# A change to a kernel

A Trainium2 kernel in Tile for eight cores. Each change is traced through the code before it is run; then its result is given, and at the end why.

## The inputs

From the reference program:

~~~python
kernel_name = 'mk_early_fusion_d1_tok_img1024_r4_79979d'
~~~

The reference program's inputs, by name, type and shape, before any split over the cores:

~~~text
x: bfloat16 [16, 3, 96, 96]
txt: bfloat16 [16, 77, 256]
L0_tok_W: bfloat16 [768, 256]
L0_tok_b: bfloat16 [256]
L0_tok_cls_token: bfloat16 [1, 1, 256]
L0_tok_pos_embedding: bfloat16 [1, 37, 256]
L0_tok_gamma: bfloat16 [256]
L0_tok_beta: bfloat16 [256]
L0_attn_W_dq: bfloat16 [128, 256]
L0_attn_W_uq: bfloat16 [256, 128]
L0_attn_W_dkv: bfloat16 [128, 256]
L0_attn_W_uk: bfloat16 [256, 128]
L0_attn_W_uv: bfloat16 [256, 128]
L0_attn_W_o: bfloat16 [256, 256]
L0_ffn_w_gate: bfloat16 [1024, 256]
L0_ffn_w_up: bfloat16 [1024, 256]
L0_ffn_w_down: bfloat16 [256, 1024]
~~~

## The kernel

This version passes the check below.

~~~python
from contextlib import ExitStack
import ml_dtypes
import numpy as np
import concourse.bass as bass
import concourse.tile as tile
from concourse import mybir
from concourse.libnrt import (
    PhysicalAddress,
    get_dma_mask_from_physical,
    logical_to_physical_core_id,
)
F32 = mybir.dt.float32
BF = mybir.dt.bfloat16
HF = mybir.dt.float16
ALU = mybir.AluOpType
ACT = mybir.ActivationFunctionType
AX = mybir.AxisListType
T = 114
E = 256
NH = 16
MAGIC = 1536.0
GROUPS = [list(range(8))]
CORE8 = ("core_a", "core_b", "hbm")
def input_shard_spec():
    return {
        "x": (CORE8, None, None, None),
        "txt": (CORE8, None, None),
        "L0_ffn_w_gate": (CORE8, None),
        "L0_ffn_w_up": (CORE8, None),
        "L0_ffn_w_down": (None, CORE8),
    }
NC_ = 128 + 5 * T
def _positions():
    p0 = np.arange(T)
    p1 = p0.copy()
    p1[:64] = np.arange(64) + 37
    p1[64:101] = np.arange(37)
    return p1, p0
def _consts():
    c = np.zeros((128, NC_), np.float32)
    c[:, :128] = np.eye(128)
    for b, pos in enumerate(_positions()):
        ok = pos[None, :] <= pos[:, None]
        m = np.where(ok, 0.0, -1e30)
        o = 128 + T + 2 * T * b
        c[:T, o : o + T] = m
        c[:T, o + T : o + 2 * T] = m.T
    o = 128
    for i in range(36):
        for r in (1 + i, 65 + i):
            c[i + 1, o + r] = 1
            c[37, o + r] = 1
    for r in (0, 64):
        c[0, o + r] = 1
        c[38, o + r] = 1
    return c.astype(ml_dtypes.bfloat16)
def kernel(tc, ins, outs):
    nc = tc.nc
    out = outs[0]
    W = ins["L0_tok_W"]
    cst_dram = nc.inline_tensor(_consts(), name="cst")
    ET = mybir.EngineType
    with (
        ExitStack() as stack,
        tc.sbuf_pool(name="sb", bufs=1) as sb,
        tc.psum_pool(name="pa", bufs=1) as pa,
    ):
        S = [pa.tile([128, 512], F32, name="S%d" % i) for i in range(4)]
        Q = [pa.tile([128, 512], F32, name="Q%d" % i) for i in range(2)]
        G = [pa.tile([128, 512], F32, name="G%d" % i) for i in range(2)]
        def st_(shape, dt, name):
            return sb.tile(shape, dt, name=name)
        def mm(out, lhsT, rhs, start=True, stop=True):
            nc.tensor.matmul(out, lhsT, rhs, start=start, stop=stop, skip_group_check=True)
        manual = stack.enter_context(ExitStack())
        manual.enter_context(tc.manual_schedule(engines={ET.PE, ET.Activation, ET.DVE, ET.Pool, ET.SP}))
        warm = st_([128, 512], BF, "warm")
        nc.vector.memset(warm[:], 0.0)
        xr = st_([72, 768], BF, "xr")
        nc.sync.dma_start(out=xr[:], in_=ins["x"].rearrange("b c (r p) w -> (b c r) (p w)", p=8))
        cst = st_([128, NC_], BF, "cst")
        nc.scalar.dma_start(out=cst[:, 0 : 128 + T], in_=cst_dram[:, 0 : 128 + T])
        wt = st_([128, 6, E], BF, "wt")
        Wv = W.rearrange("(n q) e -> q n e", q=128)
        nc.sync.dma_start(out=wt[:, 0:3, :], in_=Wv[:, 0:3, :])
        nc.sync.dma_start(out=wt[:, 3:6, :], in_=Wv[:, 3:6, :])
        pbc = st_([39, E], BF, "pbc")
        nc.scalar.dma_start(out=pbc[0:37, :], in_=ins["L0_tok_pos_embedding"][0, :, :])
        nc.gpsimd.dma_start(out=pbc[37:38, :], in_=ins["L0_tok_b"][:].unsqueeze(0))
        nc.gpsimd.dma_start(out=pbc[38:39, :], in_=ins["L0_tok_cls_token"][0, :, :])
        gam = st_([T, E], BF, "gam")
        nc.gpsimd.dma_start(out=gam[:], in_=ins["L0_tok_gamma"][:].partition_broadcast(T))
        tx = st_([T, 2, E], BF, "tx")
        beta = ins["L0_tok_beta"][:]
        txt = ins["txt"]
        fw = st_([128, 3, E], BF, "fw")
        nc.gpsimd.dma_start(out=tx[64:101, 0, :], in_=beta.partition_broadcast(37))
        nc.gpsimd.dma_start(out=fw[:, 0, :], in_=ins["L0_ffn_w_gate"][:, :])
        nc.gpsimd.dma_start(out=tx[0:37, 1, :], in_=beta.partition_broadcast(37))
        nc.gpsimd.dma_start(out=fw[:, 1, :], in_=ins["L0_ffn_w_up"][:, :])
        nc.gpsimd.dma_start(
            out=fw[:, 2, :].rearrange("p (a i) -> p a i", a=2),
            in_=ins["L0_ffn_w_down"].rearrange("(a p) i -> p a i", p=128),
        )
        wuq = st_([128, 2, 128], BF, "wuq")
        nc.sync.dma_start(out=wuq[:], in_=ins["L0_attn_W_uq"].rearrange("(a p) l -> p a l", p=128))
        wdq = st_([128, E], BF, "wdq")
        nc.sync.dma_start(out=wdq[:], in_=ins["L0_attn_W_dq"][:, :])
        nc.scalar.dma_start(out=tx[0:64, 0, :], in_=txt[1, 0:64, :])
        nc.scalar.dma_start(out=tx[37:T, 1, :], in_=txt[0, :, :])
        nc.sync.dma_start(out=tx[101:T, 0, :], in_=txt[1, 64:77, :])
        wuk = st_([128, 2, 128], BF, "wuk")
        nc.sync.dma_start(out=wuk[:], in_=ins["L0_attn_W_uk"].rearrange("(a p) l -> p a l", p=128))
        wdkv = st_([128, E], BF, "wdkv")
        nc.sync.dma_start(out=wdkv[:], in_=ins["L0_attn_W_dkv"][:, :])
        wo = st_([128, 2, E], BF, "wo")
        nc.sync.dma_start(out=wo[:], in_=ins["L0_attn_W_o"].rearrange("(a p) j -> p a j", p=128))
        nc.sync.dma_start(out=cst[:, 128 + T :], in_=cst_dram[:, 128 + T :])
        wuv = st_([128, 2, 128], BF, "wuv")
        nc.gpsimd.dma_start(out=wuv[:], in_=ins["L0_attn_W_uv"].rearrange("(a p) l -> p a l", p=128))
        nc.scalar.preload_act_table_set("natural_log_exp_and_others")
        ident = cst[:, 0:128]
        sel = cst[0:39, 128 : 128 + T]
        o = 128 + T
        maskq = [cst[0:T, o + 2 * T * b : o + 2 * T * b + T] for b in range(2)]
        maskt = [cst[0:T, o + 2 * T * b + T : o + 2 * T * b + 2 * T] for b in range(2)]
        eps = st_([128, 1], F32, "eps")
        nc.vector.memset(eps[:], 1e-5)
        neghalf = st_([128, 1], F32, "neghalf")
        nc.vector.memset(neghalf[:], -0.5)
        onesf = st_([128, 128], F32, "onesf")
        nc.vector.memset(onesf[:], 1.0)
        mq = st_([128, 2, NH, 32], HF, "mq")
        mk = st_([128, 2, NH, 32], HF, "mk")
        xT = st_([128, 12, 37], BF, "xT")
        nc.vector.memset(xT[:, :, 0:1], 0.0)
        nc.vector.memset(mq[:], 0.0)
        nc.vector.memset(mk[:], 0.0)
        negm = [st_([T, NH, 32], BF, "negm%d" % b) for b in range(2)]
        va = [st_([T, NH, 17], HF, "va%d" % b) for b in range(2)]
        for b in range(2):
            nc.vector.memset(negm[b][:], 0.0)
            nc.vector.memset(va[b][:, :, 16:17], 1.0)
        tall = st_([128, 8, 3], F32, "tall")
        wall = [st_([128, 8, E], BF, "wall%d" % t) for t in range(3)]
        oall = st_([T, 8, E], BF, "oall")
        onear = st_([T, 4, E], BF, "onear")
        ofar = st_([T, 8, E], BF, "ofar")
        own = (oall, onear)
        cc = stack.enter_context(
            tc.collective(replica_groups=GROUPS, shared_outs=[t[:] for t in (tall, *wall, oall, onear, ofar)], sems=7)
        )
        fill = Q[0]
        def fillers(n, cols=512):
            for _ in range(n):
                mm(fill[:, 0:cols], warm[:, 0:128], warm[:, 0:cols])
        def fillers2(n, bank):
            for _ in range(n):
                mm(bank[:], warm[:, 0:128], warm[:])
        fillers(5)
        xr2 = st_([72, 6, 8, 16], BF, "xr2")
        nc.vector.tensor_copy(out=xr2[:], in_=xr[:].rearrange("q (p v s) -> q v p s", p=8, v=6))
        for v in range(6):
            mm(
                S[v // 3][:, 72 * (v % 3) : 72 * (v % 3) + 72], xr2[:, v].rearrange("q p s -> q (p s)"),
                ident[0:72, 0:72].rearrange("p (r h) -> p h r", h=2),
            )
        fillers(1)
        for k in range(2):
            nc.vector.tensor_copy(
                out=xT[:, :, 1:].rearrange("p q (r v) -> p q r v", v=6)[:, :, :, 3 * k : 3 * k + 3],
                in_=S[k][:, 0:216].rearrange("p (v q r) -> p q r v", v=3, r=6),
            )
        mm(S[2][0:T, 0:E], sel, pbc[:], True, False)
        for n in range(6):
            c, hf = n // 2, n % 2
            for b in range(2):
                mm(
                    S[2][64 * b : 64 * b + 37, 0:E], xT[:, 6 * hf + 3 * b + c, :],
                    wt[:, n, :], False, n == 5,
                )
        bsel = st_([T, 2], F32, "bsel")
        for b in range(2):
            nc.vector.tensor_reduce(
                out=bsel[:, b : b + 1], in_=ident[0:T, 64 - 64 * b : 101 - 64 * b], axis=AX.X, op=ALU.add
            )
        nc.vector.tensor_scalar(
            out=bsel[:], in0=bsel[:], scalar1=1e4, scalar2=1e4, op0=ALU.mult, op1=ALU.subtract
        )
        kone = st_([128, 1], F32, "kone")
        nc.vector.tensor_reduce(
            out=kone[:], in_=ident.rearrange("p (i r) -> p i r", r=32)[:, :, 16:17], axis=AX.XY, op=ALU.add
        )
        identh = st_([128, 128], HF, "identh")
        nc.vector.tensor_copy(out=identh[:], in_=ident)
        part = st_([128, 3], F32, "part")
        def absum(i):
            nc.vector.tensor_reduce(
                out=part[:, i : i + 1], in_=fw[:, i, :], axis=AX.X, op=ALU.add, apply_absolute_value=True
            )
        absum(0)
        wuqT = st_([128, E], BF, "wuqT")
        pu_ = G[0]
        for a in range(2):
            mm(pu_[:, 128 * a : 128 * a + 128], wuq[:, a, :], ident)
        nc.scalar.copy(out=wuqT[:], in_=pu_[:, 0:E])
        fillers(1)
        pB = G[1]
        mqT = st_([128, 2, E], HF, "mqT")
        for jb in range(2):
            mm(pB[:, 256 * jb : 256 * jb + 256], wuqT[:, 128 * jb : 128 * jb + 128], wdq[:])
        pA = G[0]
        for cb in range(2):
            mm(pA[:, 256 * cb : 256 * cb + 256], wdq[:, 128 * cb : 128 * cb + 128], wuqT[:])
        wT = st_([128, 3, E], BF, "wT")
        pfw = Q[1]
        def fw_t(i):
            for a in range(2):
                mm(
                    pfw[:, 256 * (i % 2) + 128 * a : 256 * (i % 2) + 128 * a + 128],
                    fw[:, i, 128 * a : 128 * a + 128], ident,
                )
        fillers(1)
        fw_t(0)
        fw_t(1)
        fillers(1)
        h = st_([T, 2, E], F32, "h")
        st0 = st_([T, 6], F32, "st0")
        nc.vector.bn_stats(out=st0[:], in_=S[2][0:T, 0:E])
        mv0 = st_([T, 2], F32, "mv0")
        nc.vector.bn_aggr(out=mv0[:], in_=st0[:])
        t0 = st_([T, E], F32, "t0")
        nc.vector.scalar_tensor_tensor(
            out=t0[:], in0=S[2][0:T, 0:E], scalar=mv0[:, 0:1], in1=gam[:], op0=ALU.subtract, op1=ALU.mult
        )
        rb = st_([T, 2], F32, "rb")
        ln0 = st_([T, 1], F32, "ln0")
        nc.scalar.activation(out=ln0[:], in_=mv0[:, 1:2], func=ACT.Ln, bias=eps[0:T, :])
        def rstd0(b):
            nc.scalar.activation(
                out=rb[:, b : b + 1], in_=ln0[:], func=ACT.Exp, scale=-0.5, bias=bsel[:, b : b + 1]
            )
        rstd0(0)
        nc.scalar.copy(out=mqT[:].rearrange("p k e -> p (k e)"), in_=pB[:])
        rstd0(1)
        x1 = [st_([T, E], HF, "x1%d" % b) for b in range(2)]
        m1 = [st_([T, 2], F32, "m1%d" % b) for b in range(2)]
        s1 = [st_([T, 6], F32, "s1%d" % b) for b in range(2)]
        r1, ln1 = [None, None], [None, None]
        x1T = [st_([128, 2, T], HF, "x1T%d" % b) for b in range(2)]
        def blend(b):
            nc.vector.scalar_tensor_tensor(
                out=h[:, b, :], in0=t0[:], scalar=rb[:, b : b + 1], in1=tx[:, b, :], op0=ALU.mult, op1=ALU.add
            )
        def stats(b):
            nc.vector.bn_stats(out=s1[b][:], in_=h[:, b, :])
            nc.vector.bn_aggr(out=m1[b][:], in_=s1[b][:])
        def rstd1(b):
            ln1[b] = st_([T, 1], F32, "ln1%d" % b)
            r1[b] = st_([T, 1], F32, "r1%d" % b)
            nc.scalar.activation(out=ln1[b][:], in_=m1[b][:, 1:2], func=ACT.Ln, bias=eps[0:T, :])
        def rstd1_exp(b):
            nc.scalar.activation(out=r1[b][:], in_=ln1[b][:], func=ACT.Exp, scale=-0.5)
        def normed(b):
            nc.vector.tensor_scalar(
                out=x1[b][:], in0=h[:, b, :], scalar1=m1[b][:, 0:1], scalar2=r1[b][:], op0=ALU.subtract, op1=ALU.mult
            )
        def x1t(b):
            px = (S[0], G[1])[b]
            for a in range(2):
                mm(px[:, a * T : a * T + T], x1[b][:, 128 * a : 128 * a + 128], identh[0:T, 0:T])
            return px
        def x1_evac(b, px):
            eng = (nc.vector.tensor_copy, nc.scalar.copy)[b]
            eng(out=x1T[b][:].rearrange("p a t -> p (a t)"), in_=px[:, 0 : 2 * T])
        woT = st_([128, 2, E], BF, "woT")
        keffT = st_([128, E], HF, "keffT")
        for kc in range(2):
            for a in range(2):
                mm(
                    S[0][:, 256 * kc + 128 * a : 256 * kc + 128 * a + 128],
                    wo[:, a, 128 * kc : 128 * kc + 128], ident,
                )
        for jb in range(2):
            mm(S[3][:, 0:E], wuk[:, jb, :], mqT[:, jb, :], jb == 0, jb == 1)
        nc.scalar.copy(out=woT[:].rearrange("p k e -> p (k e)"), in_=S[0][:])
        blend(0)
        stats(0)
        rstd1(0)
        rstd1_exp(0)
        nc.scalar.copy(out=keffT[:], in_=S[3][:, 0:E])
        nc.scalar.mul(out=mq[:, :, :, 0:16], in_=pA[:].rearrange("p (k h d) -> p k h d", k=2, d=16), mul=0.25)
        absum(1)
        absum(2)
        def mask(i, m):
            mask_bank(S[i], m)
        def mask_bank(bank, m):
            mm(bank[0:T, 0 : 4 * T], ident[0:T, 0:T], m.unsqueeze(1).to_broadcast([T, 4, T]), True, False)
        mask(1, maskq[0])
        veff = st_([128, E], HF, "veff")
        mv = st_([128, 2, E], HF, "mv")
        for jb in range(2):
            mm(Q[0][:, 0:E], wuv[:, jb, :], woT[:, jb, :], jb == 0, jb == 1)
        normed(0)
        px0 = x1t(0)
        nc.scalar.copy(out=veff[:], in_=Q[0][:, 0:E])
        pD = G[1]
        for cb in range(2):
            mm(pD[:, 256 * cb : 256 * cb + 256], wdkv[:, 128 * cb : 128 * cb + 128], keffT[:])
        mm(S[3][:, 0:3], onesf[:], part[:])
        nc.scalar.copy(out=mk[:, :, :, 0:16], in_=pD[:].rearrange("p (k h d) -> p k h d", k=2, d=16))
        tot = st_([128, 3], F32, "tot")
        nc.scalar.copy(out=tot[:], in_=S[3][:, 0:3])
        inc = cc.remote_dma_broadcast_einops(tall[:], tot[:], remote_sem=cc.sems[0], repeat="R p f -> S p R f")
        cc.wait_inc(cc.sems[0], inc, acquire=[tall[:]])
        for cb in range(2):
            mm(S[2][:, 256 * cb : 256 * cb + 256], wdkv[:, 128 * cb : 128 * cb + 128], veff[:])
        blend(1)
        x1_evac(0, px0)
        qT = [st_([128, 4 * T], HF, "qT%d" % b) for b in range(2)]
        q2 = [st_([128, 4 * T], HF, "q2%d" % b) for b in range(2)]
        kT = [st_([128, 4 * T], HF, "kT%d" % b) for b in range(2)]
        pq, pk = Q, G
        def project(b, m, p):
            for c in range(4):
                for kc in range(2):
                    mm(
                        p[:, c * T : c * T + T], m[:, kc, 4 * c : 4 * c + 4, :].rearrange("p h d -> p (h d)"),
                        x1T[b][:, kc, :], c == 0 and kc == 0, kc == 1,
                    )
        def q_evac(b):
            nc.scalar.copy(out=qT[b][:], in_=pq[b][:, 0 : 4 * T])
        def k_evac(b):
            o, i = kT[b][:], pk[b][:, 0 : 4 * T]
            if b == 0:
                nc.vector.tensor_scalar(out=o, in0=i, scalar1=kone[:], scalar2=None, op0=ALU.add)
            else:
                nc.scalar.activation(out=o, in_=i, func=ACT.Identity, bias=kone[:])
        pv = (G[0], Q[0])
        def vv(b):
            for kc in range(2):
                mm(pv[b][0:T, 0:E], x1T[b][:, kc, :], mv[:, kc, :], kc == 0, kc == 1)
        def va_evac(b):
            nc.scalar.copy(
                out=va[b][:, :, 0:16], in_=pv[b][0:T, 0:E].rearrange("p (h d) -> p h d", d=16)
            )
        def scores(banks, lhs, rhs):
            for c in range(4):
                ct = slice(c * T, c * T + T)
                for i, bank in banks:
                    r = slice(32 * i, 32 * i + 32)
                    mm(bank[0:T, ct], lhs[r, ct], rhs[r, ct], False, c == 3)
        def row_max(b, i, bank):
            nc.vector.tensor_reduce(
                out=negm[b][:].rearrange("p (c i) r -> p c i r", i=4)[:, :, i, 16],
                in_=bank[0:T, 0 : 4 * T].rearrange("p (c k) -> p c k", c=4),
                axis=AX.X, op=ALU.max, negate=True,
            )
        def sub_max(b):
            for c in range(4):
                mm(
                    pq[b][:, c * T : c * T + T], negm[b][:, 4 * c : 4 * c + 4, :].rearrange("p h r -> p (h r)"),
                    ident[0:T, 0:T], False, True,
                )
            (nc.scalar.copy, nc.vector.tensor_copy)[b](out=q2[b][:], in_=pq[b][:, 0 : 4 * T])
        ex = [st_([T, 4, 4 * T], BF, "ex%d" % b) for b in range(2)]
        py = (G[0], Q[1])
        def expo(b, i, bank):
            nc.scalar.activation(out=ex[b][:, i, :], in_=bank[0:T, 0 : 4 * T], func=ACT.Exp)
        def pvmm(b, ii):
            for i in ii:
                for c in range(4):
                    hh = 4 * c + i
                    mm(py[b][0:T, 17 * hh : 17 * hh + 17], ex[b][:, i, c * T : c * T + T], va[b][:, hh, :])
        def weight_stats():
            nc.gpsimd.tensor_tensor(out=ws4[:], in0=tall[:, 0:4, :], in1=tall[:, 4:8, :], op=ALU.add)
            nc.gpsimd.tensor_tensor(out=ws2[:], in0=ws4[:, 0:2, :], in1=ws4[:, 2:4, :], op=ALU.add)
            nc.gpsimd.tensor_tensor(out=wmean[:], in0=ws2[:, 0, :], in1=ws2[:, 1, :], op=ALU.add)
            nc.gpsimd.tensor_scalar(
                out=wmean[:], in0=wmean[:], scalar1=1.0 / (1024 * 256), scalar2=1e-5, op0=ALU.mult, op1=ALU.max
            )
            for k in range(2):
                nc.gpsimd.tensor_scalar(
                    out=thr[:, k, :], in0=wmean[:], scalar1=0.5 - k, scalar2=1.0, op0=ALU.mult, op1=ALU.mult
                )
        ws4 = st_([128, 4, 3], F32, "ws4")
        ws2 = st_([128, 2, 3], F32, "ws2")
        wmean = st_([128, 3], F32, "wmean")
        thr = st_([128, 2, 3], F32, "thr")
        sgn = st_([128, 2, 3, E], BF, "sgn")
        tern = [st_([128, E], BF, "tern%d" % t) for t in range(3)]
        def ternary(eng, i):
            for k in range(2):
                eng.tensor_scalar(
                    out=sgn[:, k, i, :], in0=wT[:, i, :], scalar1=thr[:, k, i : i + 1], scalar2=None,
                    op0=(ALU.is_gt, ALU.is_lt)[k],
                )
            eng.tensor_tensor(out=tern[i][:], in0=sgn[:, 0, i, :], in1=sgn[:, 1, i, :], op=ALU.subtract)
        def share(i):
            inc = cc.remote_dma_broadcast_einops(
                wall[i][:], tern[i][:], remote_sem=cc.sems[1 + i], repeat="R p f -> S p R f"
            )
            cc.wait_inc(cc.sems[1 + i], inc, acquire=[wall[i][:]])
        project(0, mq, pq[0])
        project(0, mk, pk[0])
        stats(1)
        rstd1(1)
        nc.vector.tensor_copy(out=wT[:, 0:2, :], in_=pfw[:].rearrange("p (i e) -> p i e", i=2))
        rstd1_exp(1)
        nc.scalar.copy(out=mv[:].rearrange("p k e -> p (k e)"), in_=S[2][:])
        q_evac(0)
        normed(1)
        mask(3, maskq[0])
        mask(0, maskq[0])
        px1 = x1t(1)
        x1_evac(1, px1)
        k_evac(0)
        mask(2, maskq[0])
        weight_stats()
        for a in range(2):
            mm(Q[1][:, 128 * a : 128 * a + 128], fw[:, 2, 128 * a : 128 * a + 128], ident)
        nc.scalar.copy(out=wT[:, 2, :], in_=Q[1][:, 0:E])
        for i in range(3):
            ternary(nc.gpsimd, i)
            share(i)
        scores([(i, S[i]) for i in range(4)], qT[0], kT[0])
        project(1, mk, pk[1])
        k_evac(1)
        project(1, mq, pq[1])
        q_evac(1)
        for i in range(4):
            row_max(0, i, S[i])
        vv(0)
        va_evac(0)
        first = (S[0], S[1], G[1], S[2])
        for bank in first:
            mask_bank(bank, maskq[1])
        scores(list(enumerate(first)), qT[1], kT[1])
        sub_max(0)
        for i in range(4):
            row_max(1, i, first[i])
        second = (S[3], G[0], S[0], S[1])
        for bank in second[:3]:
            mask_bank(bank, maskt[0])
        vv(1)
        va_evac(1)
        mask_bank(second[3], maskt[0])
        scores(list(enumerate(second)), kT[0], q2[0])
        for i in range(4):
            expo(0, i, second[i])
        third = (Q[0], G[1], S[2], S[3])
        mask_bank(Q[0], maskt[1])
        mask_bank(G[1], maskt[1])
        sub_max(1)
        mask_bank(S[2], maskt[1])
        mask_bank(S[3], maskt[1])
        pvmm(0, (0, 1))
        scores(list(enumerate(third)), kT[1], q2[1])
        for i in range(4):
            expo(1, i, third[i])
        pvmm(0, (2, 3))
        fillers2(2, S[1])
        pvmm(1, (0, 1))
        fillers2(1, S[1])
        pvmm(1, (2,))
        fillers2(1, S[1])
        pvmm(1, (3,))
        h1 = [st_([T, E], F32, "h1%d" % b) for b in range(2)]
        xqT = [st_([128, 2, T], BF, "xqT%d" % b) for b in range(2)]
        sg = [st_([T, 3], F32, "sg%d" % b) for b in range(2)]
        sl = [st_([T, 2, 512], F32, "sl%d" % b) for b in range(2)]
        z = [st_([T, 1024], F32, "z%d" % b) for b in range(2)]
        zq = [st_([T, 2, 512], HF, "zq%d" % b) for b in range(2)]
        zT = [st_([128, 8, T], BF, "zT%d" % b) for b in range(2)]
        def small(n, name):
            return st_([T, n], F32, name)
        xqs = [None, None]
        dsq = st_([T, E], BF, "dsq")
        pyv, rs, hs, m2, r2, d, am, qs, qr, sx, ama, rc, qz, sz, sd = ([None, None] for _ in range(15))
        def alloc(b):
            n = "%d" % b
            pyv[b] = py[b][0:T, 0 : 17 * NH].rearrange("p (h d) -> p h d", d=17)
            rs[b] = small(NH, "rs" + n)
            hs[b], m2[b] = small(1, "hs" + n), small(1, "m2" + n)
            for one, w, nm in (
                (r2, 1, "r2"), (am, 1, "am"), (qs, 1, "qs"), (qr, 1, "qr"), (sx, 1, "sx"), (ama, 1, "ama"),
                (rc, 1, "rc"), (qz, 1, "qz"), (sz, 1, "sz"), (sd, 1, "sd"), (d, E, "d"),
            ):
                one[b] = small(w, nm + n)
            xqs[b] = st_([T, E], HF, "xq" + n)
        def head_sum(b):
            nc.vector.reciprocal(out=rs[b][:], in_=pyv[b][:, :, 16])
        def head_norm(b):
            nc.vector.tensor_tensor(
                out=h1[b][:].rearrange("p (h d) -> p h d", d=16), in0=pyv[b][:, :, 0:16],
                in1=rs[b][:].unsqueeze(2).to_broadcast([T, NH, 16]), op=ALU.mult,
            )
        def resid2(b):
            nc.vector.tensor_tensor_reduce(
                out=h1[b][:], in0=h1[b][:], in1=h[:, b, :], scale=1.0, scalar=0.0,
                op0=ALU.add, op1=ALU.add, accum_out=hs[b][:],
            )
        def center2(b):
            nc.vector.tensor_scalar(
                out=d[b][:], in0=h1[b][:], scalar1=256.0, scalar2=hs[b][:], op0=ALU.mult, op1=ALU.subtract
            )
        def var2(b):
            nc.scalar.activation(
                out=dsq[:], in_=d[b][:], func=ACT.Square, scale=1.0 / 4096, accum_out=m2[b][:]
            )
        def rstd2(b):
            nc.gpsimd.tensor_scalar(
                out=r2[b][:], in0=m2[b][:], scalar1=1e-5, scalar2=65536e-10, op0=ALU.add, op1=ALU.mult
            )
            nc.gpsimd.tensor_tensor(out=r2[b][:], in0=r2[b][:], in1=neghalf[0:T], op=ALU.pow)
        def amax2(b):
            nc.vector.tensor_reduce(out=am[b][:], in_=d[b][:], axis=AX.X, op=ALU.max, apply_absolute_value=True)
        def qscale2(b):
            nc.vector.reciprocal(out=qs[b][:], in_=am[b][:])
            nc.vector.tensor_scalar(
                out=qr[b][:], in0=qs[b][:], scalar1=1.0 / (256e-5 * 1e-5 ** 0.5), scalar2=127.0,
                op0=ALU.min, op1=ALU.mult,
            )
        def quant2(b):
            nc.vector.tensor_scalar(
                out=xqs[b][:], in0=d[b][:], scalar1=qr[b][:], scalar2=MAGIC, op0=ALU.mult, op1=ALU.add
            )
        def dequant2(b):
            nc.gpsimd.tensor_scalar(
                out=sx[b][:], in0=am[b][:], scalar1=r2[b][:], scalar2=1.0, op0=ALU.mult, op1=ALU.max
            )
            nc.gpsimd.tensor_scalar(
                out=sg[b][:], in0=wmean[0:T, :], scalar1=sx[b][:], scalar2=1e-5 / 127.0, op0=ALU.mult, op1=ALU.mult
            )
        pxq = [None, None]
        def xq_t(b):
            pxq[b] = G[b]
            for a in range(2):
                mm(pxq[b][:, a * T : a * T + T], xqs[b][:, 128 * a : 128 * a + 128], identh[0:T, 0:T])
        def xq_evac(b):
            nc.scalar.activation(
                out=xqT[b][:].rearrange("p a t -> p (a t)"), in_=pxq[b][:, 0 : 2 * T], func=ACT.Copy, bias=-MAGIC
            )
        def ffn_in(b, hf, t):
            for kc in range(2):
                mm(
                    S[2 * hf + t][0:T, :], xqT[b][:, kc, :],
                    wall[t][:, 4 * hf : 4 * hf + 4, 128 * kc : 128 * kc + 128], kc == 0, kc == 1,
                )
        def silu(b, hf):
            nc.scalar.activation(
                out=sl[b][:, hf, :], in_=S[2 * hf][0:T, :], func=ACT.Silu, scale=sg[b][:, 0:1]
            )
        def zmul(b, hf):
            nc.vector.scalar_tensor_tensor(
                out=z[b][:, 512 * hf : 512 * hf + 512], in0=S[2 * hf + 1][0:T, :], scalar=sg[b][:, 1:2], in1=sl[b][:, hf, :],
                op0=ALU.mult, op1=ALU.mult,
            )
        uu = st_([T, 512], F32, "uu")
        def zmul_pool(b, hf):
            nc.scalar.activation(out=uu[:], in_=S[2 * hf + 1][0:T, :], func=ACT.Copy, scale=sg[b][:, 1:2])
            nc.gpsimd.tensor_tensor(
                out=z[b][:, 512 * hf : 512 * hf + 512], in0=uu[:], in1=sl[b][:, hf, :], op=ALU.mult
            )
        def zmax(b):
            nc.vector.tensor_reduce(
                out=ama[b][:], in_=z[b][:], axis=AX.X, op=ALU.max, apply_absolute_value=True
            )
        def zscale(b):
            nc.vector.reciprocal(out=rc[b][:], in_=ama[b][:])
            nc.vector.tensor_scalar(
                out=qz[b][:], in0=rc[b][:], scalar1=1e5, scalar2=127.0, op0=ALU.min, op1=ALU.mult
            )
            nc.gpsimd.tensor_scalar(
                out=sz[b][:], in0=ama[b][:], scalar1=1e-5, scalar2=1.0 / 127.0, op0=ALU.max, op1=ALU.mult
            )
            nc.gpsimd.tensor_tensor(out=sd[b][:], in0=sz[b][:], in1=wmean[0:T, 2:3], op=ALU.mult)
        parts = [slice(0, 144), slice(144, E)]
        def zquant(b):
            zo = zq[b][:].rearrange("p h f -> p (h f)")
            def on_act(lo, hi):
                nc.scalar.activation(
                    out=zo[:, lo:hi], in_=z[b][:, lo:hi], func=ACT.Copy, scale=qz[b][:], bias=MAGIC
                )
            def on(eng, lo, hi):
                eng.tensor_scalar(
                    out=zo[:, lo:hi], in0=z[b][:, lo:hi], scalar1=qz[b][:], scalar2=MAGIC, op0=ALU.mult, op1=ALU.add
                )
            if b == 0:
                on_act(0, 512)
                on_act(512, 1024)
            else:
                on(nc.vector, 0, 320)
                on(nc.gpsimd, 320, 512)
                on_act(512, 1024)
                for cols in parts:
                    result(0, cols)
        zbanks = (Q[0], Q[1], S[0], S[1])
        zorder = ((0, 1, 2, 3), (0, 2, 3, 1))
        def zq_t(b):
            for i in zorder[b]:
                for j in range(2):
                    a = 2 * i + j
                    mm(
                        zbanks[i][:, j * T : j * T + T], zq[b][:, a // 4, 128 * (a % 4) : 128 * (a % 4) + 128],
                        identh[0:T, 0:T],
                    )
        def z_evac(b, i):
            o = zT[b][:, 2 * i : 2 * i + 2, :].rearrange("p a t -> p (a t)")
            p = zbanks[i][:, 0 : 2 * T]
            if b == 1 and i == 3:
                nc.vector.tensor_scalar(out=o, in0=p, scalar1=-MAGIC, scalar2=None, op0=ALU.add)
            else:
                nc.scalar.activation(out=o, in_=p, func=ACT.Copy, bias=-MAGIC)
        pd = [None, None]
        def down(b, cols=slice(0, E)):
            pd[b] = G[b if cols.start == 0 else 0]
            n = cols.stop - cols.start
            order = [2 * i + j for i in zorder[b] for j in range(2)]
            for a in order:
                mm(pd[b][0:T, 0:n], zT[b][:, a, :], wall[2][:, a, cols], a == order[0], a == order[-1])
        def result(b, cols):
            nc.vector.scalar_tensor_tensor(
                out=own[b][:, 0, cols], in0=pd[b][0:T, cols] if b == 0 else pd[b][0:T, 0 : cols.stop - cols.start], scalar=sd[b][:],
                in1=h1[b][:, cols], op0=ALU.mult, op1=ALU.add,
            )
        alloc(0)
        alloc(1)
        head_sum(0)
        head_norm(0)
        resid2(0)
        center2(0)
        var2(0)
        nc.scalar.preload_act_table(ACT.Silu)
        rstd2(0)
        amax2(0)
        qscale2(0)
        head_sum(1)
        dequant2(0)
        quant2(0)
        fillers2(4, Q[0])
        xq_t(0)
        head_norm(1)
        fillers2(2, Q[0])
        xq_evac(0)
        ffn_in(0, 0, 0)
        resid2(1)
        center2(1)
        var2(1)
        rstd2(1)
        amax2(1)
        qscale2(1)
        dequant2(1)
        quant2(1)
        silu(0, 0)
        ffn_in(0, 1, 0)
        silu(0, 1)
        ffn_in(0, 0, 1)
        xq_t(1)
        xq_evac(1)
        ffn_in(0, 1, 1)
        zmul(0, 0)
        zmul(0, 1)
        zmax(0)
        ffn_in(1, 0, 0)
        silu(1, 0)
        ffn_in(1, 0, 1)
        zmul_pool(1, 0)
        ffn_in(1, 1, 0)
        silu(1, 1)
        ffn_in(1, 1, 1)
        zscale(0)
        zmul(1, 1)
        zquant(0)
        fillers2(3, G[1])
        zq_t(0)
        for i in zorder[0]:
            z_evac(0, i)
        zmax(1)
        down(0)
        zscale(1)
        zquant(1)
        fillers2(1, G[1])
        zq_t(1)
        for i in zorder[1]:
            z_evac(1, i)
        halves = [slice(0, 144), slice(144, E)]
        for cols in halves:
            down(1, cols)
            result(1, cols)
        for arm in tc.SwitchCoreId([ET.Pool, ET.SP, ET.Activation], n=256):
            rank, node = arm.logical % 8, arm.node_id_4
            root = logical_to_physical_core_id(arm.logical - rank, node, trn_type="TRN2")
            to = PhysicalAddress.from_phys(root, node_id=node)
            near = [
                logical_to_physical_core_id(arm.logical - rank + r, node, trn_type="TRN2") for r in range(8)
            ]
            masks = [get_dma_mask_from_physical(p, root) for p in near]
            assert all((m == masks[0]) == (r < 4) for r, m in enumerate(masks))
            from_near = sum(bin(m).count("1") for m in masks[1:4])
            from_far = sum(bin(m).count("1") for m in masks[4:])
            def to_root(b, cols, dst, sem):
                cc.remote_dma(
                    dst[:, rank, cols], own[b][:, 0, cols], remote_sem=cc.sems[sem],
                    pid=to.pnc, routing_id=to.rid, dma_engine_mask=masks[rank],
                )
            def to_all(b, cols, dst, sem):
                cc.remote_dma_broadcast_einops(
                    dst[:, :, cols], own[b][:, 0, cols], remote_sem=cc.sems[sem], repeat="R p f -> S p R f"
                )
            if rank:
                to_root(0, parts[0], oall, 4)
                to_all(0, parts[1], oall, 4)
            if 0 < rank < 4:
                for cols in halves:
                    to_root(1, cols, onear, 5)
            if rank >= 4:
                to_root(1, slice(0, 64), ofar, 6)
                to_all(1, slice(64, 144), ofar, 6)
                to_all(1, halves[1], ofar, 6)
            here = rank == 0
            cc.wait_inc(cc.sems[4], 14 + here * (from_near + from_far), acquire=[oall[:, 1:8]])
            if here:
                cc.wait_inc(cc.sems[5], 2 * from_near, acquire=[onear[:, 1:4]])
            cc.wait_inc(cc.sems[6], 16 + here * from_far, acquire=[ofar[:]])
            if rank == 0:
                first, last = (out.rearrange("(r b) t e -> b t r e", b=2)[i] for i in (1, 0))
                for eng, ranks in ((nc.gpsimd, slice(0, 1)), (nc.sync, slice(1, 8))):
                    eng.dma_start(out=first[37:101, ranks], in_=oall[0:64, ranks])
                    eng.dma_start(out=first[0:37, ranks], in_=oall[64:101, ranks])
                    eng.dma_start(out=first[101:T, ranks], in_=oall[101:T, ranks])
                nc.gpsimd.dma_start(out=last[:, 0], in_=onear[:, 0])
                nc.sync.dma_start(out=last[:, 1:4], in_=onear[:, 1:4])
                nc.scalar.dma_start(out=last[:, 4:8], in_=ofar[:, 4:8])
~~~

## The check

Each version is built for the chip and then run in the instruction-level simulator with its race detector on. The run must end, and the outputs must be finite and agree with the reference within bounds. A version can fail by a data race, a semaphore race, a deadlock, NaN or inf, wrong values, a read of memory that it has not written, or a refusal by the build. The simulator fills memory that was never written with NaN and refuses most reads of bytes that still belong to an earlier tile. Tile gives a tile its slot at its first write; tiles of one tag take their slots in the order in which the code first writes them, while other ready work may be reordered; a deadlock over slots is found when the kernel is built. The race detector takes semaphore waits and drains, with what follows from them, as order. Queue order serves between TensorE's matmuls and transposes, except in the row-tile case below; on another engine it does not order a compute instruction's write after an earlier compute instruction's read, whatever the distance. It also counts as data races, when nothing orders them, two engines on one PSUM bank and 32-partition quadrant, reads included; two matmuls from different row tiles of one tiling mode into one bank and quadrant; and two Pool instructions in which different Q7 cores both read or both write the same 16 partitions, the cores being counted from each operand's start partition. A wait on an engine's compute instruction covers its earlier compute instructions. Most reads of SBUF or PSUM bytes last written under another tensor's name are refused, padding included.

## Change 1, to the kernel above

~~~diff
--- before.py
+++ after.py
@@ -336,12 +336,12 @@
                 nc.vector.tensor_scalar(out=o, in0=i, scalar1=kone[:], scalar2=None, op0=ALU.add)
             else:
                 nc.scalar.activation(out=o, in_=i, func=ACT.Identity, bias=kone[:])
-        pv = (G[0], Q[0])
+        pv = (G[0], S[1])
         def vv(b):
             for kc in range(2):
                 mm(pv[b][0:T, 0:E], x1T[b][:, kc, :], mv[:, kc, :], kc == 0, kc == 1)
         def va_evac(b):
-            nc.scalar.copy(
+            (nc.scalar.copy, nc.vector.tensor_copy)[b](
                 out=va[b][:, :, 0:16], in_=pv[b][0:T, 0:E].rearrange("p (h d) -> p h d", d=16)
             )
         def scores(banks, lhs, rhs):
@@ -439,31 +439,29 @@
         sub_max(0)
         for i in range(4):
             row_max(1, i, first[i])
-        second = (S[3], G[0], S[0], S[1])
-        for bank in second[:3]:
+        second = (S[3], G[0], S[0], Q[0])
+        for bank in second:
             mask_bank(bank, maskt[0])
+        scores(list(enumerate(second)), kT[0], q2[0])
         vv(1)
         va_evac(1)
-        mask_bank(second[3], maskt[0])
-        scores(list(enumerate(second)), kT[0], q2[0])
         for i in range(4):
             expo(0, i, second[i])
-        third = (Q[0], G[1], S[2], S[3])
-        mask_bank(Q[0], maskt[1])
+        third = (G[1], S[2], S[3], S[1])
         mask_bank(G[1], maskt[1])
         sub_max(1)
-        mask_bank(S[2], maskt[1])
-        mask_bank(S[3], maskt[1])
+        for bank in third[1:]:
+            mask_bank(bank, maskt[1])
         pvmm(0, (0, 1))
         scores(list(enumerate(third)), kT[1], q2[1])
         for i in range(4):
             expo(1, i, third[i])
         pvmm(0, (2, 3))
-        fillers2(2, S[1])
+        fillers2(2, Q[0])
         pvmm(1, (0, 1))
-        fillers2(1, S[1])
+        fillers2(1, Q[0])
         pvmm(1, (2,))
-        fillers2(1, S[1])
+        fillers2(1, Q[0])
         pvmm(1, (3,))
         h1 = [st_([T, E], F32, "h1%d" % b) for b in range(2)]
         xqT = [st_([128, 2, T], BF, "xqT%d" % b) for b in range(2)]
@@ -634,8 +632,8 @@
         nc.scalar.preload_act_table(ACT.Silu)
         rstd2(0)
         amax2(0)
+        head_sum(1)
         qscale2(0)
-        head_sum(1)
         dequant2(0)
         quant2(0)
         fillers2(4, Q[0])
~~~

### Trace

1. The diff by hunk.
 - `pv` moves the second value projection from `Q[0]` to `S[1]`.
 - `va_evac(1)` moves from ScalarE to VectorE.
 - `second` swaps `S[1]` for `Q[0]`, and `scores(... kT[0], q2[0])` now precedes `vv(1)`/`va_evac(1)`.
 - `third` becomes `(G[1], S[2], S[3], S[1])`, so each score index i meets another bank; three masks follow `sub_max(1)`.
 - Four `fillers2` matmuls go to `Q[0]` rather than `S[1]`.
 - `head_sum(1)` moves ahead of `qscale2(0)`.
 No semaphore, tag or SBUF size changes.

2. `Q[0]` up to the new mask. `project(0, mq, pq[0])` opens it with one start at c=0, kc=0; the other columns have clear bits, are overwritten at kc=0 and added to at kc=1. `q_evac(0)` reads it. `sub_max(0)` then adds with start False on columns 0:456. Does anything start a matmul in `Q[0]` between these? `x1t(1)` uses `G[1]`, the third weight transpose uses `Q[1]`, `project(1, ...)` uses `G[1]` and `Q[1]`, `vv(0)` uses `G[0]`, and the masks of `first` use S0, S1, G1, S2. None does, so the sum is intact.

3. The new `mask_bank(Q[0], maskt[0])` starts the bank and overwrites 0:456 on partitions 0:114. Could it destroy the sum before `q2[0]` is taken? `sub_max(0)` ends with `(nc.scalar.copy, nc.vector.tensor_copy)[b](out=q2[b][:], in_=pq[b][:, 0 : 4 * T])`, written earlier in the code. The mask write is a write after that read on one PSUM tile, for which Tile generates the wait. The mask therefore lands after the copy. `scores` needs `q2[0]` anyway, so no cycle is added.

4. The four banks of `second` with indices 0..3. S3 (i=0) last held `scores` of batch 0 with i=3, read by `row_max(0, 3, S[3])`; G0 (i=1) held `vv(0)`, read by `va_evac(0)`; S0 (i=2) held `first[0]`, read by `row_max(1, 0, ...)`; Q0 (i=3) was closed in step 3. Each mask follows such a read. First trip: c=0 puts row tiles 0, 32, 64, 96 into S3, G0, S0, Q0. Last trip c=3 repeats these with columns 342:456. Within a bank the row tile is constant in this `scores` call, so two row tiles of this call never meet in one bank. The masks contract over 114 rows and are queue-ordered before; the scores accumulate because the mask set every bit in 0:456 on all four quadrants.

5. `vv(1)` in `S[1]`. S1 holds `first[1]`, scores of batch 1, i=1. Is it still needed? Its only reader is `row_max(1, 1, first[1])`, which stands before `vv(1)`. So `vv(1)` waits on VectorE, and row tile 32 in S1 is complete because `row_max` waited on it. `kc == 0` starts the bank, columns 0:256; kc=1 adds. Inputs `x1T[1]` and `mv` were written by `x1_evac(1, px1)` and the ScalarE copy of `S[2]`, long before.

6. `va_evac(1)` on VectorE: input fp32 PSUM, one PSUM input, output fp16 in SBUF with 16 of every 17 columns. The Trainium skill allows VectorE PSUM reads, and the narrow-write problem concerns only PSUM outputs, while `va[1]` is in SBUF. Column 16 comes from `nc.vector.memset(va[b][:, :, 16:17], 1.0)`. The sole reader, `pvmm(1, ...)`, is later and gets a wait on VectorE instead of ScalarE.

7. Can the new engine orders form a cycle? PE: `sub_max(0)`, masks, scores(second), `vv(1)`, mask G1, `sub_max(1)`, masks S2, S3, S1, `pvmm(0,(0,1))`, scores(third). VectorE: `row_max(1, 0..3)`, `va_evac(1)`, `q2[1]` copy. ScalarE: `va_evac(0)`, `q2[0]` copy, `expo(0, 0..3)`, `expo(1, 0..3)`. PE scores(second) waits for the `q2[0]` copy, which needs only `sub_max(0)`. `vv(1)` needs `row_max(1,1)`, already fed by scores(first). `va_evac(1)` needs `vv(1)`; `q2[1]` needs `sub_max(1)`, which needs `row_max(1, 3)` and not `va_evac(1)`. The S1 mask needs `va_evac(1)`, and the S3 mask needs `expo(0,0)`, which needs only scores(second). Every wait points backwards.

8. `third`: G1 (i=0) follows `row_max(1,2)`; S2 (i=1) follows `row_max(1,3)`; S3 (i=2) follows `expo(0, 0, S[3])`; S1 (i=3) follows `va_evac(1)`. S1 was last used by full-row `vv(1)`, whose bits cover 0:256; the mask starts the bank again and writes 0:456, so stale `first[1]` columns 256:456 are overwritten. Does the index permutation matter? `scores` and `expo(1, i, third[i])` both use the same enumeration, and `ex[1][:, i]` goes by i, not by bank.

9. `sub_max(1)` adds onto `Q[1]`, whose last start is `project(1, mq, pq[1])`; no changed line writes Q1 before it. `pvmm(1)` writes `py[1] = Q[1]` after the `q2[1]` read on VectorE, which scores(third) already requires.

10. Fillers in `Q[0]`. The first two follow `pvmm(0, (2, 3))`, which needs `expo(0, 3, Q[0])`; that same read is the last reader of Q0, and Tile orders the 512-column overwrite after it. The fillers' results are not read. Later `fillers2(4, Q[0])` and `zq_t(0)` are on the same queue; `zq_t` starts every block it writes and `z_evac` reads just 0:228. `warm` is memset at the top.

11. S1 after the change: `expo(1, 3, S[1])` is its reader, and `ffn_in(0, 0, 1)` is the next writer with start at kc=0, so it waits on ScalarE. S0's next writer, `ffn_in(0, 0, 0)`, follows `expo(0, 2, S[0])`. S2 and S3 in `ffn_in(0, 1, ...)` follow `expo(1, 1)` and `expo(1, 2)`. Do fillers in S1 matter to anybody once removed? Nothing read them.

12. `head_sum(1)` reads column 16 of each head of Q1 and writes `rs[1]`, allocated by `alloc(1)` above. All `pvmm(1, ...)` are issued on PE before any later PE work, and they depend on `expo(1)` and `va[1]`, not on `qscale2(0)`. VectorE may stall there, but no cycle arises: ScalarE `var2(0)` follows `expo(1)` and does not wait on it. `qscale2(0)` still has `am[0]` from `amax2(0)`, and `head_norm(1)` still comes after `rs[1]`.

13. Bank collisions: ScalarE `expo(0, ...)` on S3, G0, S0, Q0 may run beside VectorE reading S1 and PE writing G1, Q1, S2; these are different banks. Same-bank pairs are all dependent through the tile and serialised.

14. No fault was found. The riskiest new access is the mask start on `Q[0]` over the `sub_max(0)` sum, closed by the preceding `q2[0]` copy of the same tile. Next is `S[1]` passing through row_max, `vv(1)`, mask and `expo(1, 3)`, each handover having a tracked read. The forecast is that the version passes.

Verdict before the run: it passes the check (chance of passing: 90 in 100).

### Result

The version passed the check.

## Why change 1 passed

A near version produced NaN or inf:

~~~text
concourse.bass_interp.WorkerFailure: Worker process crashed during simulation: 1 (exit code 1), 2 (exit code 1), 3 (exit code 1), 4 (exit code 1), 5 (exit code 1), 6 (exit code 1), 7 (exit code 1), 8 (exit code 1)
Worker 1 raised bass_rust.NonfiniteError: va1_164 has 120 nonfinite elements, 6.191950464396285%
(The other workers' errors are in this exception's `raised`, and on stderr.)
~~~

From that version to this one:

~~~diff
--- before.py
+++ after.py
@@ -440,5 +440,4 @@
         for i in range(4):
             row_max(1, i, first[i])
-        va_evac(1)
         second = (S[3], G[0], S[0], Q[0])
         for bank in second:
@@ -446,4 +445,5 @@
         scores(list(enumerate(second)), kT[0], q2[0])
         vv(1)
+        va_evac(1)
         for i in range(4):
             expo(0, i, second[i])
~~~

`S[1]` now serves four uses in turn: `first[1]` scores, `vv(1)`, the third-round mask, and the scores read by `expo(1, 3, ...)`. The easiest break is what `va_evac(1)` finds there. Rule, which the two runs bear out: under `tc.manual_schedule` tracked dependencies follow the written order, so a read takes the value of the write that precedes it in the code. Here `vv(1)` stands just before `va_evac(1)`. Its `kc == 0` matmul starts the bank after `row_max(1, 1, ...)` has read it.

The near version had `va_evac(1)` ahead of `vv(1)`. It copied batch 1's masked scores into `va[1]`, an `HF` tile, where -1e30 is far outside the fp16 range and likely became -inf. The message's count fits exactly. 120 is 6.19195% of 1938 = 114 × 17, the size of the operand `va[b][:, hh, :]`. Batch 1 takes `p0`, plain causal, so head 0 (columns 0 to 15) has 15 + 14 + … + 1 = 120 masked entries. That points to the first `pvmm(1, (0, 1))` read, likely, since the message does not name the instruction.

The other handovers hold: the `q2[0]` copy precedes the new `Q[0]` mask, and `va_evac(1)` precedes the `S[1]` mask.

On a chip. No chip run of this version is shown, and a pass in the simulator leaves that open.

The trace in hindsight. The forecast was right. Steps 5, 7 and 8 decided it: `row_max(1, 1, ...)` before `vv(1)`, "`va_evac(1)` needs `vv(1)`", and the `S[1]` mask after `va_evac(1)`. The trace ranked `Q[0]` as the riskiest place and `S[1]` second; the near version failed in `S[1]`. The pass settles the cycle question of steps 7 and 12 and, for the simulator, the bank question of step 13. No verdict rested on left-out lines.

To carry over. When a change moves a matmul result into a PSUM bank that held masked scores, check that its evacuation is written after the matmul and before the next mask: an earlier read is ordered and race-free, yet takes the old -1e30 values.
